# A change to a kernel

A Trainium2 kernel in raw Bass. Each change is traced through the code before it is run; then its result is given, and at the end why.

## The inputs

From the reference program:

~~~python
kernel_name = 'mk_conv_attn_hybrid_d4_conv_nchw512_r2_e3ce12'
~~~

The reference program's inputs, by name, type and shape:

~~~text
x: float32 [4, 256, 32, 32]
L0_conv_g_w: float32 [1, 256]
L0_conv_g_b: float32 [1]
L0_conv_theta_w: float32 [1, 256]
L0_conv_theta_b: float32 [1]
L0_conv_phi_w: float32 [1, 256]
L0_conv_phi_b: float32 [1]
L0_conv_w_w: float32 [256, 1]
L0_conv_w_b: float32 [256]
L0_conv_bn_gamma: float32 [256]
L0_conv_bn_beta: float32 [256]
L0_conv_bn_mean: float32 [256]
L0_conv_bn_var: float32 [256]
L0_conv_fc1_w: float32 [32, 256]
L0_conv_fc2_w: float32 [256, 32]
L1_conv_Wq: float32 [256, 256]
L1_conv_Wkv: float32 [512, 256]
L1_conv_Wo: float32 [256, 256]
L1_conv_bo: float32 [256]
L2_attn_ip_w: float32 [256, 256]
L2_attn_ip_b: float32 [256]
L2_attn_fw_ln_g: float32 [2, 256]
L2_attn_fw_ln_b: float32 [2, 256]
L2_attn_fw_slow_w: float32 [2, 776, 256]
L2_attn_fw_out_w: float32 [2, 256, 256]
L2_attn_ff_ln_g: float32 [256]
L2_attn_ff_ln_b: float32 [256]
L2_attn_ff_w1: float32 [1024, 256]
L2_attn_ff_b1: float32 [1024]
L2_attn_ff_w2: float32 [256, 1024]
L2_attn_ff_b2: float32 [256]
L2_ffn_input_patterns: float32 [1024, 256]
L2_ffn_process_input_weights: float32 [512, 1024]
L2_ffn_process_values: float32 [512, 128]
L2_ffn_output_input_weights: float32 [1024, 128]
L2_ffn_output_patterns: float32 [1024, 256]
L3_attn_w_qkv: float32 [256, 768]
L3_attn_conv_w: float32 [8, 8]
L3_attn_conv_b: float32 [8]
L3_attn_bn_gamma: float32 [8]
L3_attn_bn_beta: float32 [8]
L3_attn_w_out: float32 [256, 256]
L3_attn_b_out: float32 [256]
L3_ffn_w1: float32 [8, 256, 512]
L3_ffn_b1: float32 [8, 512]
L3_ffn_w2: float32 [8, 512, 256]
L3_ffn_b2: float32 [8, 256]
L3_ffn_wg: float32 [256, 8]
L3_ffn_bg: float32 [8]
~~~

## The kernel

This version passes the check below. Parts that the changes do not touch are left out, as marked.

~~~python
from contextlib import ExitStack
import concourse.bass as bass
from concourse import mybir
ALU = mybir.AluOpType
ACT = mybir.ActivationFunctionType
AX = mybir.AxisListType
F32 = mybir.dt.float32
P = 128
B, C, HW = 4, 256, 1024
T = B * HW
CH = C // P
GROUP = 512
NG = T // GROUP
TILE = 128
NT = T // TILE
HEADS, DH = 8, 32
# ... lines 17 to 24 left out
        self.eng, self.sem, self.n = eng, sem, 0
# ... lines 26 to 42 left out
class Core:
    def __init__(self, nc, ctx, d):
        self.nc, self.ctx, self.d, self.sems = nc, ctx, d, []
        self.X = self.sb("X", [P, CH, T])
# ... lines 47 to 52 stand in the diff
    def sb(self, name, shape, ctx=None):
        return (ctx or self.ctx).enter_context(self.nc.sbuf_tensor(name, shape, F32))
    def sem(self, name):
        self.sems.append(self.nc.alloc_semaphore(name=name))
        return self.sems[-1]
# ... lines 58 to 64 left out
    def const(self, name, lo=0, hi=P):
        return self.K[lo:hi, CONST[name], :]
    def load_table(self, act, func):
        act.activation(self.warm[:, self.warmed:self.warmed + 1], self.K[:, 0, 0:1], func)
# ... lines 69 to 87 stand in the diff
    W = 14
    R = 32
    with ExitStack() as ctx:
        sb = lambda n, s: k.sb(n, s, ctx)
        rep = sb("c_rep", [P, 3, CH, P])
        rep_b = sb("c_rep_b", [P, 3])
        fc1 = sb("c_fc1", [P, CH, R])
        fc2 = sb("c_fc2", [R, C])
        wv = sb("c_wv", [P, CH, C])
        wo = sb("c_wo", [P, CH, C])
# ... lines 98 to 119 left out
        s_w, s_map, s_th, s_pool, s_fc1, s_hid, s_fc2, s_exp, s_gst, s_gavg, s_gvar, s_gsd, s_pg, s_joint = (
# ... lines 121 to 140 stand in the diff
                        for q in range(3):
# ... lines 142 to 159 left out
                def average(b):
                    pe.wait_ge(s_gst, b + 1)
                    at = 16 + 2 * CH * b
                    pe.matmul(bank[6][:, at:at + 2 * CH], k.const("gn_avg"), gs[:, b, :],
# ... lines 164 to 169 stand in the diff
                    squeeze(b - 1)
                    average(b - 2)
                squeeze(B - 1)
# ... lines 173 to 178 stand in the diff
                    for o in range(CH):
                        for n in range(2):
                            for h in range(CH):
                                mm = pe.matmul(bank[base + 2 * o + n][:, 0:2 * W * W],
                                               w[:, h, P * o:P * o + P],
                                               src[:, h, 2 * n:2 * n + 2, :].rearrange("p b w -> p (b w)"),
                                               start=(h == 0), stop=(h == CH - 1))
# ... lines 186 to 192 stand in the diff
                    act.wait_ge(s_map, b + 1)
# ... lines 194 to 225 left out
            @block.vector
# ... lines 227 to 232 stand in the diff
                own.done(dve.tensor_tensor(inv[:, 1, :], inv[:, 0, :], vec("bn_gamma"), ALU.mult))
                own.done(dve.tensor_tensor(inv[:, 2, :], inv[:, 1, :], vec("w_w"), ALU.mult))
                own.done(dve.tensor_scalar(inv[:, 2, :], inv[:, 2, :], 1.0 / HW, None, ALU.mult))
# ... lines 236 to 242 stand in the diff
                        own.done(dve.scalar_tensor_tensor(J[:, :], bank[3 * n + 1][:, :], rep_b[:, 1:2],
# ... lines 244 to 320 left out
                            last = dve.tensor_tensor(v, v, o, ALU.add)
# ... lines 322 to 328 stand in the diff
        sq = k.sb(f"{name}_sq", [P, SET, CH, GROUP], ctx)
# ... lines 330 to 343 stand in the diff
            @block.tensor
            def _(pe):
                def mean(g):
# ... lines 347 to 400 left out
            def _(dve):
# ... lines 402 to 425 left out
                for g in range(SET, NG):
# ... lines 427 to 445 stand in the diff
        quarter = lambda j: slice(32 * j, 32 * j + 32)
        part = lambda j: slice(HALF * (j % 2), HALF * (j % 2) + HALF)
        pair = lambda j: slice(64 * (j // 2), 64 * (j // 2) + 64)
# ... lines 449 to 464 stand in the diff
                    for h in range(CH):
                        mm = pe.matmul(bank[o], w[:, h, P * o:P * o + P], to[:, h, GROUP * g:GROUP * g + GROUP],
                                       start=(h == 0), stop=(h == CH - 1))
                    mm.then_inc(s_mm, 1)
# ... lines 469 to 492 left out
                def spread_roots(s):
                    pe.wait_ge(s_rstd, s + 1)
                    if s:
                        pe.wait_ge(s_out, 2 * s)
                    for j in (0, 2, 1, 3):
                        mm = pe.matmul(bank[6 + j // 2][:, part(j)],
# ... lines 499 to 518 stand in the diff
            def _(act):
                k.load_table(act, ACT.Sqrt)
                act.wait_ge(s_eps, 1)
# ... lines 522 to 542 left out
                if shift is not None:
                    act.wait_ge(s_shift, NG * CH)
            @block.vector
            def _(dve):
                def take(g, o):
# ... lines 548 to 554 stand in the diff
                    if add:
                        dve.scalar_tensor_tensor(ap, bank[o], k.vec(bias, o) if bias else 0.0, ap,
                                                 ALU.add, ALU.add).then_inc(s_ev, 1)
# ... lines 558 to 575 left out
                for t in range(NS + 2):
# ... lines 577 to 587 left out
                    if t >= 2:
# ... lines 589 to 614 stand in the diff
                            if f >= 4:
                                pe.wait_ge(s_relu, i * 2 * FT + u * FT + f - 3)
                            for h in range(CH):
                                mm = pe.matmul(bank[f % 4][:, :], w1[:, h, P * f:P * f + P],
                                               H[:, h, bass.ds(i * 2 * GROUP + u * GROUP, GROUP)],
                                               start=(h == 0), stop=(h == CH - 1))
                            mm.then_inc(s_up, 1)
                        pe.wait_ge(s_relu, i * 2 * FT + (u + 1) * FT)
                        pe.wait_ge(s_out, i * 4 + 2 * u + 2)
                        for o in range(CH):
                            for f in range(FT):
                                mm = pe.matmul(bank[4 + 2 * u + o][:, :], w2[:, f, P * o:P * o + P],
                                               hid[:, u, f, :], start=(f == 0), stop=(f == FT - 1))
# ... lines 628 to 634 stand in the diff
                            act.wait_ge(s_up, i * 2 * FT + u * FT + f + 1)
                            act.activation(hid[:, u, f, :], bank[f % 4][:, :], ACT.Relu,
                                           bias=b1[:, f:f + 1]).then_inc(s_relu, 1)
            @block.vector
            def _(dve):
                k.credit(dve, s_out, 4)
                with dve.Fori(0, NG // 2) as i:
                    for u in range(2):
                        for o in range(CH):
                            dve.wait_ge(s_down, i * 4 + 2 * u + o + 1)
                            to = Y[:, o, bass.ds(i * 2 * GROUP + u * GROUP, GROUP)]
                            dve.scalar_tensor_tensor(to, bank[4 + 2 * u + o][:, :], k.vec("ff_b2", o), to,
                                                     ALU.add, ALU.add).then_inc(s_out, 1)
                            dve.wait_ge(s_out, i * 4 + 2 * u + o + 5)
                            sum_to = k.X[:, o, bass.ds(i * 2 * GROUP + u * GROUP, GROUP)]
                            dve.tensor_tensor(sum_to, sum_to, to, ALU.add).then_inc(s_x, 1)
# ... lines 651 to 664 stand in the diff
# ... lines 665 to 667 left out
        tr = sb("tr", [P, 3, 2, TILE])
        compact = lambda n: sb(n, [P, HEADS, DH])
        l8, l8t, bg, loff, z1, z2, tt, z3, l2 = (compact(n) for n in "l8 l8t bg loff z1 z2 tt z3 l2".split())
        qm = sb("qm", [P, HEADS, DH])
# ... lines 672 to 675 left out
        r0, rk = sb("r0", [P, HEADS, 2, DH]), sb("rk", [P, HEADS, 2, DH])
# ... lines 677 to 685 stand in the diff
# ... lines 686 to 688 left out
        place = lambda g, j: 4 * (j % 2) + 2 * g + j // 2
# ... lines 690 to 703 left out
# ... lines 704 to 710 stand in the diff
                    if inv:
                        sp.wait_ge(s_qm, v + 1)
                        sp.dma_start(there(v, 2), qm[:, :, :].rearrange("p h j -> p (h j)")).then_inc(s_om, 16)
# ... lines 714 to 752 left out
            def _(pe):
# ... lines 754 to 823 left out
                def body(i, new, inv, sol, rec):
# ... lines 825 to 917 left out
                    if new:
# ... lines 919 to 925 stand in the diff
                def spread(to, of, scale, sig, at=rows):
# ... lines 927 to 985 left out
            def _(dve):
# ... lines 987 to 1091 left out
                        solved(s)
# ... lines 1093 to 1114 stand in the diff
    NJ = LANES * (EACH + max(SET_OUT))
    lane = lambda j: j % LANES
    turn_of = lambda j: j // LANES - SET_OUT[lane(j)]
    real = lambda j: 0 <= j < NJ and 0 <= turn_of(j) < EACH
    layer = lambda j: turn_of(j) % 3
# ... lines 1120 to 1130 stand in the diff
        total = sb("total", [P, LANES, 2])
# ... lines 1132 to 1139 left out
        at = sb("at", [P, 2]); mine = sb("mine", [P, 2, 8]); best = sb("best", [P, 2, 8]); kth = sb("kth", [P, 2, 2])
# ... lines 1141 to 1149 stand in the diff
# ... lines 1150 to 1169 left out
        middle = lambda l: 2 * LAYERS[l][1] - 1 - LAYERS[l][0]
# ... lines 1171 to 1183 stand in the diff
                def begin(j):
                    pool.wait_ge(s_g, n_act(j - 1, 1))
# ... lines 1186 to 1220 left out
            def _(pe):
# ... lines 1222 to 1273 left out
                def to_result(s):
# ... lines 1275 to 1280 left out
                    pe.wait_ge(s_tc, n_turn(s, 1))
                    for h in range(CH):
                        for c in range(N_OUT // P):
                            mm = pe.matmul(bank[2][:, 2 * TILE * h:2 * TILE * h + 2 * TILE], w_out[:, c, P * h:P * h + P],
# ... lines 1285 to 1294 stand in the diff
                            scores(s, 1)
# ... lines 1296 to 1461 left out
        def _(pe):
            for u in range(2):
                mm = pe.matmul(k.bank[0][0:1, 0:1], unsure[:, u:u + 1], k.const("one")[:, 0:1], start=(u == 0),
                               stop=(u == 1))
            mm.then_inc(s_sum, 1)
        @block.vector
        def _(dve):
            dve.wait_ge(s_sum, 1)
            dve.tensor_copy(flag[:, :], k.bank[0][0:1, 0:1]).then_inc(s_flag, 1)
            dve.wait_ge(s_flag, 1)
@stage
def search_stage(k, H):
    nc, d = k.nc, k.d
    TAKEN = -(2.0 ** 100)
    N_IN, N_PROC, N_OUT, D_PV = 1024, 512, 1024, 128
    K_IN, K_PROC, K_OUT = 128, 64, 128
    with ExitStack() as ctx:
        sb = lambda n, s: k.sb(f"ps_{n}", s, ctx)
        w_in = sb("w_in", [P, CH, N_IN])
        w_proc = sb("w_proc", [P, N_IN // P, N_PROC])
        w_val = sb("w_val", [P, N_PROC // P, D_PV])
        w_oi = sb("w_oi", [P, N_OUT])
        w_out = sb("w_out", [P, N_OUT // P, C])
        stage = sb("stage", [P, CH, TILE])
# ... lines 1486 to 1488 left out
        ex = sb("ex", [P, N_PROC]); tot = sb("tot", [P, 2])
# ... lines 1490 to 1494 left out
        with nc.Block() as block:
            @block.sync
            def _(sp):
                for to, n in ((w_in, "pt_in"), (w_proc, "pt_proc"), (w_val, "pt_val"), (w_out, "pt_out")):
                    sp.dma_start(to[:, :, :], d[n]).then_inc(s_w, 16)
                sp.dma_start(w_oi[:, :], d["pt_oi"]).then_inc(s_w, 16)
            @block.gpsimd
            def _(pool):
                with pool.Fori(0, NT) as i:
                    pool.wait_ge(s_a, i + 1)
                    pool.tensor_copy(stage[:, :, :], H[:, :, bass.ds(i * TILE, TILE)]).then_inc(s_staged, 1)
# ... lines 1506 to 1552 left out
            def _(act):
                flat = lambda ap: ap.rearrange("p b n -> p (b n)")
                k.credit(act, s_go, 1)
                with act.Fori(0, NT) as i:
                    act.wait_ge(s_a, i + 2)
                    act.activation(acts[:, :], flat(psum[:, 0:2, :]), ACT.Gelu).then_inc(s_g, 1)
                    act.wait_ge(s_t, i + 1)
                    act.activation(flat(keptT[:, :, :]), flat(psum[:, 2:4, :]), ACT.Copy).then_inc(s_tc, 1)
                    act.wait_ge(s_p, i + 1)
                    act.activation(acts[:, 0:N_PROC], bank[4], ACT.Gelu).then_inc(s_gp, 1)
                    act.wait_ge(s_top, i + 1)
                    act.activation(ex[:, :], acts[:, 0:N_PROC], ACT.Exp, bias=top[:, 0:1]).then_inc(s_ex, 1)
                    act.wait_ge(s_tp, i + 1)
                    act.activation(flat(keptT[:, 0:4, :]), bank[5], ACT.Copy).then_inc(s_tpc, 1)
                    act.wait_ge(s_ag, i + 1)
                    act.activation(agg[:, :], bank[6][:, 0:TILE], ACT.Copy).then_inc(s_agc, 1)
                    act.wait_ge(s_o, i + 1)
                    act.activation(acts[:, :], flat(psum[:, 0:2, :]), ACT.Gelu).then_inc(s_go, 1)
                    act.wait_ge(s_to, i + 1)
                    act.activation(flat(keptT[:, :, :]), flat(psum[:, 2:4, :]), ACT.Copy).then_inc(s_toc, 1)
            @block.vector
            def _(dve):
# ... lines 1575 to 1583 left out
                with dve.Fori(0, NT) as i:
# ... lines 1585 to 1602 left out
                    dve.wait_ge(s_y, i + 1)
                    dve.tensor_copy(H[:, :, bass.ds(i * TILE, TILE)],
# ... lines 1605 to 1611 stand in the diff
    NB = HW // QB
    MT = HW // P
    NPAIR = HEADS // 2
    TI = NB * NQ
# ... lines 1616 to 1626 stand in the diff
        qd = sb("qd", [P, 2, NPAIR, 2, QT_])
        ex = sb("ex", [P, 2, HW])
        nm = sb("nm", [P, 2]); rsum = sb("rsum", [P, 2]); rinv = sb("rinv", [P, 2])
        mix = sb("mix", [P, 2, HEADS * QT_])
        Aq = sb("Aq", [P, 2, HW])
# ... lines 1632 to 1648 stand in the diff
        flat2 = lambda ap: ap.rearrange("p b n -> p (b n)")
# ... lines 1650 to 1662 stand in the diff
                    sp.dma_start(to, zero[:, :].unsqueeze(1).broadcast_to(to.shape)).then_inc(s_zeroed, 16)
                sp.wait_ge(s_zeroed, 16 * len(rows_in))
            @block.gpsimd
            def _(pool):
                def masked(b, i, u):
                    pool.wait_ge(s_s, b * TI + i + 1)
                    src = q[:, :, bass.ds(i * QT_, QT_)].unsqueeze(2).broadcast_to([P, NPAIR, 2, QT_])
                    pool.tensor_tensor(qd[:, u, :, :, :], src,
                                       qmask[:, :, :].unsqueeze(1).broadcast_to([P, NPAIR, 2, QT_]),
                                       ALU.mult).then_inc(s_qd, 1)
                def weights(b, i, u):
                    pool.wait_ge(s_rinv, b * TI + i + 1)
# ... lines 1675 to 1681 stand in the diff
                    pool.wait_ge(s_v, b + 1)
                    pool.tensor_copy(hb[:, :, :], H[:, :, bass.ds(b * HW, HW)]).then_inc(s_hb, 1)
                    pool.wait_ge(s_q_act, b * 8 + 8)
                    pool.wait_ge(s_q_dve, b * 8 + 8)
# ... lines 1686 to 1691 left out
                    for u in range(2):
# ... lines 1693 to 1699 stand in the diff
                with pe.Fori(0, B) as b:
                    def project():
                        pe.wait_ge(s_hb, b + 1)
# ... lines 1703 to 1849 left out
# ... lines 1850 to 1856 stand in the diff
                dve.wait_ge(s_run, 1)
                with dve.Fori(0, B) as b:
                    def maxima(i, u):
                        dve.wait_ge(s_s, b * TI + i + 3)
# ... lines 1861 to 1938 left out
                for h in range(CH):
                    for b in range(B):
                        to = H[:, h, HW * b:HW * b + HW]
# ... lines 1942 to 1948 stand in the diff
    NH = 2
    TPH = NT // NH
    NS = TPH * 2 + E
    S = NS * NH
    I32, U32 = mybir.dt.int32, mybir.dt.uint32
    rows_out = [nc.dram_tensor(f"ex_rows_out{hh}", (NS * P, C), F32).ap() for hh in range(NH)]
    with ExitStack() as ctx:
# ... lines 1956 to 1964 stand in the diff
        mask = sb("mask", [P, NH, TPH, E])
        ping = sb("ping", [P, TPH, E]); pong = sb("pong", [P, TPH, E])
        over = sb("over", [P, E, TPH])
        cnt = sb("cnt", [P, 4, E]); past = sb("past", [P, NS, E]); ends = sb("ends", [P, NS]); place = sb("place", [P, TPH])
        owner = ctx.enter_context(nc.sbuf_tensor("ex_owner", [P, S], I32))
        at = ctx.enter_context(nc.sbuf_tensor("ex_at", [P, 2, NT], U32))
        gate = sb("gate", [P, 2, NT])
        m1 = sb("m1", [P, TPH]); gs = sb("gs", [P, TPH])
        xs = sb("xs", [P, 4, C]); xt = sb("xt", [P, 2, CH, P])
# ... lines 1974 to 1982 stand in the diff
        s_x, s_st, s_got = ([k.sem(f"s_ex_{n}{r}") for r in range(4)] for n in ("x", "st", "got"))
        bank = k.bank
        NJ = NS // 4
        def home(i):
            if i < TPH:
                return tok[:, i, :]
            return H[:, (i - TPH) // 8, C * ((i - TPH) % 8):C * ((i - TPH) % 8) + C]
# ... lines 1990 to 1998 stand in the diff
                def load(hh, s, r):
                    sp.dma_start(xs[:, r, :], rows_in[hh][bass.ds(s * P, P), :]).then_inc(s_x[r], 16)
# ... lines 2001 to 2003 left out
                for hh in range(NH):
# ... lines 2005 to 2011 left out
                    with sp.Fori(1, NJ) as j:
                        for r in range(4):
                            sp.wait_ge(s_xt, j * 4 + (hh * NS + r - 3))
                            load(hh, j * 4 + r, r)
# ... lines 2016 to 2021 stand in the diff
                    pool.wait_ge(s_place, hh + 1)
                    for i in range(TPH * hh, TPH * hh + TPH):
                        pool.wait_ge(s_ttc, i + 1)
# ... lines 2025 to 2040 left out
                for i in range(TPH, NT):
                    pool.wait_ge(s_acc, TPH if i < TPH + 4 else i - 3)
# ... lines 2043 to 2049 stand in the diff
                            t = (hh * 4 + q) * 512
# ... lines 2051 to 2138 left out
            def _(act):
                for hh in range(NH):
                    act.wait_ge(s_lt, hh + 1)
                    act.activation(lt[:, hh, :], bank[4 + hh], ACT.Copy).then_inc(s_ltc, 1)
                for hh in range(NH):
                    act.wait_ge(s_sub, hh + 1)
                    act.activation(ge[:, TPH * hh:TPH * hh + TPH, :], cmp_[:, :, :], ACT.Exp).then_inc(s_exp, 1)
                    for i in range(TPH * hh, TPH * hh + TPH):
                        act.wait_ge(s_tt, i + 1)
                        act.activation(home(i), bank[i % 4][:, 0:C], ACT.Copy).then_inc(s_ttc, 1)
                act.wait_ge(s_wz, 64)
                act.wait_ge(s_place, 2)
                with act.Fori(0, S // 2) as j:
                    for u in range(2):
                        s = j * 2 + u
                        e = act.value_load(owner[0:1, bass.ds(s, 1)], min_val=0, max_val=E - 1)
                        act.wait_ge(s_turn, s + 1)
                        for f in range(FT):
                            last = act.activation(ht[:, u, f, :], bank[4 + u][:, P * f:P * f + P], ACT.Relu,
                                                  bias=b1[:, bass.ds(e, 1), f])
                        last.then_inc(s_relu, 1)
# ... lines 2160 to 2166 stand in the diff
                    l, g, m = lg[:, mine, :], ge[:, mine, :], mask[:, hh, :, :]
                    dve.wait_ge(s_lg, hh + 1)
# ... lines 2169 to 2287 left out
                        add(i - 1)
# ... lines 2289 to 2331 stand in the diff
    same = lambda n: i // n == j // n
# ... lines 2333 to 2387 left out
    num = np.stack([np.arange(8), np.arange(8) + 0.5])
# ... lines 2389 to 2409 left out
    num = np.concatenate([np.arange(16) * 128, np.arange(40)])
# ... lines 2411 to 2426 left out
~~~

## The check

Each version is built for the chip and then run in the instruction-level simulator with its race detector on. The run must end, and the outputs must be finite and agree with the reference within bounds. A version can fail by a data race, a semaphore race, a deadlock, NaN or inf, wrong values, a read of memory that it has not written, or a refusal by the build. The simulator fills memory that was never written with NaN and refuses most reads of bytes that still belong to an earlier tile.

## Change 1, to the kernel above

~~~diff
--- before.py
+++ after.py
@@ -47,6 +47,8 @@
         self.K = self.sb("K", [P, len(CONST), P])
         self.V = self.sb("V", [P, len(VEC), CH])
         self.warm = self.sb("warm", [P, 32])
+        self.dense_w = self.sb("dense_w", [P, CH, C])
+        self.flag = ctx.enter_context(nc.sbuf_tensor("flag", [1, 1], mybir.dt.int32))
         self.warmed = 0
         self.psum = ctx.enter_context(nc.psum_tensor("psum", [P, 8, 512], F32))
         self.bank = [self.psum[:, i, :] for i in range(8)]
@@ -69,19 +71,11 @@
         self.warmed += 1
     def vec(self, name, half):
         return self.V[:, VEC[name], half:half + 1]
-@stage
-def load_stage(k):
-    nc, d = k.nc, k.d
-    s = k.sem("s_loaded")
-    with nc.Block() as block:
-        @block.sync
-        def _(sp):
-            sp.dma_start(k.K[:, :, :], d["const"]).then_inc(s, 16)
-            sp.dma_start(k.V[:, :, :], d["vec"]).then_inc(s, 16)
-            for h in range(CH):
-                sp.dma_start(k.X[:, h, :].rearrange("p (b n) -> p b n", b=B),
-                             d["x"][:, P * h:P * h + P, :].rearrange("b p n -> p b n")).then_inc(s, 16)
-            sp.wait_ge(s, 16 * (2 + CH))
+def load_ahead(sp, sem, ahead):
+    for to, there in ahead:
+        sp.dma_start(to, there).then_inc(sem, 16)
+    if ahead:
+        sp.wait_ge(sem, 16 * len(ahead))
 @stage
 def conv_stage(k):
     nc, d, X = k.nc, k.d, k.X
@@ -121,20 +115,33 @@
             k.sem("s_c_" + n) for n in "w map th pool fc1 hid fc2 exp gst gavg gvar gsd pg joint".split())
         s_var, s_std, s_vps, s_vm, s_ops, s_om, s_dch = (
             k.sem("s_c_" + n) for n in "var std vps vm ops om dch".split())
+        s_const, s_fc, s_attn = (k.sem("s_c_" + n) for n in "const fc attn".split())
+        s_x = [k.sem(f"s_c_x{b}") for b in range(B)]
         bank = k.bank
         with nc.Block() as block:
             @block.sync
             def _(sp):
+                def image(b):
+                    for h in range(CH):
+                        sp.dma_start(X[:, h, b * HW:b * HW + HW], d["x"][b, P * h:P * h + P, :]).then_inc(s_x[b], 16)
                 sp.dma_start(rep[:, :, :, :], d["rep"]).then_inc(s_w, 16)
+                image(0)
                 sp.dma_start(rep_b[:, :], d["rep_b"]).then_inc(s_w, 16)
-                sp.dma_start(fc1[:, :, :], d["fc1"]).then_inc(s_w, 16)
-                sp.dma_start(fc2[:, :], d["fc2"]).then_inc(s_w, 16)
-                sp.dma_start(wv[:, :, :], d["wv"]).then_inc(s_w, 16)
-                sp.dma_start(wo[:, :, :], d["wo"]).then_inc(s_w, 16)
+                sp.dma_start(k.V[:, :, :], d["vec"]).then_inc(s_const, 16)
+                sp.dma_start(k.K[:, :, :], d["const"]).then_inc(s_const, 16)
+                image(1)
+                sp.dma_start(fc1[:, :, :], d["fc1"]).then_inc(s_fc, 16)
+                sp.dma_start(fc2[:, :], d["fc2"]).then_inc(s_fc, 16)
+                image(2)
+                image(3)
+                sp.dma_start(wv[:, :, :], d["wv"]).then_inc(s_attn, 16)
+                sp.dma_start(wo[:, :, :], d["wo"]).then_inc(s_attn, 16)
+                sp.wait_ge(s_const, 32)
             @block.tensor
             def _(pe):
-                pe.wait_ge(s_w, 96)
+                pe.wait_ge(s_w, 32)
                 def maps(b):
+                    pe.wait_ge(s_x[b], 16 * CH)
                     if b:
                         pe.wait_ge(s_joint, b)
                     for n in range(2):
@@ -164,6 +171,8 @@
                               start=True, stop=True).then_inc(s_gavg, 1)
                 maps(0)
                 maps(1)
+                pe.wait_ge(s_fc, 32)
+                pe.wait_ge(s_const, 32)
                 squeeze(0)
                 for b in range(2, B):
                     maps(b)
@@ -173,6 +182,7 @@
                 average(B - 2)
                 average(B - 1)
                 pe.wait_ge(s_pg, B)
+                pe.wait_ge(s_attn, 32)
                 for src, w, sig, base, ready in ((pg, wv, s_vps, 0, None), (vm, wo, s_ops, 4, s_vm)):
                     if ready is not None:
                         pe.wait_ge(ready, 4)
@@ -186,7 +196,7 @@
                             mm.then_inc(sig, 1)
             @block.scalar
             def _(act):
-                act.wait_ge(s_w, 96)
+                act.wait_ge(s_w, 32)
                 act.wait_ge(s_var, 1)
                 act.activation(inv[:, 1, :], inv[:, 0, :], ACT.Sqrt).then_inc(s_std, 1)
                 def take(b):
@@ -227,6 +237,7 @@
             def _(dve):
                 own = Steps(dve, s_dch)
                 vec = lambda n: k.V[:, VEC[n], :]
+                dve.wait_ge(s_const, 32)
                 dve.tensor_scalar(inv[:, 0, :], vec("bn_var"), EPS, None, ALU.add).then_inc(s_var, 1)
                 dve.wait_ge(s_std, 1)
                 own.done(dve.reciprocal(inv[:, 0, :], inv[:, 1, :]))
@@ -236,7 +247,7 @@
                 own.done(dve.tensor_tensor(inv[:, 3, :], vec("w_b"), vec("bn_mean"), ALU.subtract))
                 own.done(dve.tensor_tensor(inv[:, 3, :], inv[:, 3, :], inv[:, 1, :], ALU.mult))
                 own.done(dve.tensor_tensor(inv[:, 3, :], inv[:, 3, :], vec("bn_beta"), ALU.add))
-                dve.wait_ge(s_w, 96)
+                dve.wait_ge(s_w, 32)
                 def joint(b):
                     dve.wait_ge(s_th, b + 1)
                     for n in range(2):
@@ -322,7 +333,7 @@
                 last.then_inc(s_dch, 1)
                 dve.wait_ge(s_dch, own.n + 1)
 @stage
-def norm_stage(k, name, src, dst, gain=None, shift=None):
+def norm_stage(k, name, src, dst, gain=None, shift=None, ahead=()):
     nc = k.nc
     SET = NG // 2
     with ExitStack() as ctx:
@@ -330,14 +341,17 @@
         std = k.sb(f"{name}_std", [P, 2, GROUP], ctx)
         rstd = k.sb(f"{name}_rstd", [P, 2, GROUP], ctx)
         eps = k.sb(f"{name}_eps", [P, 1], ctx)
-        s_eps, s_mean, s_cen, s_sq, s_msq, s_std, s_rstd, s_bc, s_out, s_shift = (
-            k.sem(f"s_{name}_{n}") for n in "eps mean cen sq msq std rstd bc out shift".split())
+        s_eps, s_mean, s_cen, s_sq, s_msq, s_std, s_rstd, s_bc, s_out, s_shift, s_next = (
+            k.sem(f"s_{name}_{n}") for n in "eps mean cen sq msq std rstd bc out shift next".split())
         bank = k.bank
         at = lambda ap, g: ap[:, :, GROUP * g:GROUP * g + GROUP]
         both = lambda ap: ap.unsqueeze(1).broadcast_to([P, CH, GROUP])
         quarter = lambda j: slice(32 * j, 32 * j + 32)
         wide = lambda g: bank[4 + g % SET]
         with nc.Block() as block:
+            @block.sync
+            def _(sp):
+                load_ahead(sp, s_next, ahead)
             @block.gpsimd
             def _(pool):
                 pool.memset(eps[:, :], EPS).then_inc(s_eps, 1)
@@ -427,19 +441,19 @@
                     scale(g)
                 dve.wait_ge(s_out, NG)
 @stage
-def dense_norm_stage(k, name, dst, to, w_dram=None, bias=None, add=None, gain=None, shift=None):
+def dense_norm_stage(k, name, dst, to, dense=True, bias=None, add=None, gain=None, shift=None, ahead=()):
     nc = k.nc
     NS, HALF = NG // 2, GROUP // 2
+    w = k.dense_w
     with ExitStack() as ctx:
-        w = k.sb(f"{name}_w", [P, CH, C], ctx)
         sq = k.sb(f"{name}_sq", [P, 2, CH, GROUP], ctx)
         mrow = k.sb(f"{name}_mrow", [P, 2, HALF], ctx)
         std = k.sb(f"{name}_std", [P, 2, HALF], ctx)
         rstd = k.sb(f"{name}_rstd", [P, 2, HALF], ctx)
         eps = k.sb(f"{name}_eps", [P, 1], ctx)
-        s_w, s_eps, s_mm, s_ev, s_mq, s_mrow, s_bm, s_cen, s_sq, s_msq, s_std, s_rstd, s_br, s_out, s_shift = (
+        s_next, s_eps, s_mm, s_ev, s_mq, s_mrow, s_bm, s_cen, s_sq, s_msq, s_std, s_rstd, s_br, s_out, s_shift = (
             k.sem(f"s_{name}_{n}")
-            for n in "w eps mm ev mq mrow bm cen sq msq std rstd br out shift".split())
+            for n in "next eps mm ev mq mrow bm cen sq msq std rstd br out shift".split())
         bank = k.bank
         at = lambda ap, g: ap[:, :, GROUP * g:GROUP * g + GROUP]
         both = lambda ap: ap.unsqueeze(1).broadcast_to([P, CH, GROUP])
@@ -449,16 +463,14 @@
         with nc.Block() as block:
             @block.sync
             def _(sp):
-                if w_dram is not None:
-                    sp.dma_start(w[:, :, :], w_dram).then_inc(s_w, 16)
-                    sp.wait_ge(s_w, 16)
+                load_ahead(sp, s_next, ahead)
             @block.gpsimd
             def _(pool):
                 pool.memset(eps[:, :], EPS).then_inc(s_eps, 1)
             @block.tensor
             def _(pe):
-                def dense(g, o):
-                    if w_dram is None or g >= NG:
+                def multiply(g, o):
+                    if not dense or g >= NG:
                         return
                     if g:
                         pe.wait_ge(s_ev, 2 * (g - 1) + o + 1)
@@ -499,20 +511,18 @@
                                        k.const("ident")[pair(j), 32 * j:32 * j + 1].broadcast_to([64, P]),
                                        rstd[pair(j), s % 2, :], start=True, stop=True)
                     mm.then_inc(s_br, 1)
-                if w_dram is not None:
-                    pe.wait_ge(s_w, 16)
                 pe.wait_ge(s_eps, 1)
                 for t in range(NS + 2):
-                    dense(2 * t, 0)
+                    multiply(2 * t, 0)
                     if 1 <= t <= NS:
                         means(t - 1)
-                    dense(2 * t, 1)
+                    multiply(2 * t, 1)
                     if 1 <= t <= NS:
                         spread_means(t - 1)
                     if t >= 2:
                         spread_roots(t - 2)
-                    dense(2 * t + 1, 0)
-                    dense(2 * t + 1, 1)
+                    multiply(2 * t + 1, 0)
+                    multiply(2 * t + 1, 1)
                     if 1 <= t <= NS:
                         squares(t - 1)
             @block.scalar
@@ -548,7 +558,7 @@
                     if g >= NG:
                         return
                     ap = at(dst, g)[:, o, :]
-                    if w_dram is None:
+                    if not dense:
                         dve.tensor_tensor(ap, ap, at(to, g)[:, o, :], ALU.add).then_inc(s_ev, 1)
                         return
                     dve.wait_ge(s_mm, 2 * g + o + 1)
@@ -589,26 +599,21 @@
                         scale(2 * t - 3)
                 dve.wait_ge(s_out, NG)
 @stage
-def ffn_stage(k, H, Y):
-    nc, d = k.nc, k.d
+def ffn_stage(k, H, Y, weights, ahead):
+    nc = k.nc
+    w1, w2, b1 = weights
     FF = 1024
     FT = FF // P
     with ExitStack() as ctx:
-        w1 = k.sb("ff_w1", [P, CH, FF], ctx)
-        w2 = k.sb("ff_w2", [P, FT, C], ctx)
-        b1 = k.sb("ff_b1", [P, FT], ctx)
         hid = k.sb("ff_hid", [P, 2, FT, GROUP], ctx)
-        s_w, s_up, s_relu, s_down, s_out, s_x = (k.sem(f"s_ff_{n}") for n in "w up relu down out x".split())
+        s_next, s_up, s_relu, s_down, s_out, s_x = (k.sem(f"s_ff_{n}") for n in "next up relu down out x".split())
         bank = k.bank
         with nc.Block() as block:
             @block.sync
             def _(sp):
-                sp.dma_start(w1[:, :, :], d["ff_w1"]).then_inc(s_w, 16)
-                sp.dma_start(w2[:, :, :], d["ff_w2"]).then_inc(s_w, 16)
-                sp.dma_start(b1[:, :], d["ff_b1"]).then_inc(s_w, 16)
+                load_ahead(sp, s_next, ahead)
             @block.tensor
             def _(pe):
-                pe.wait_ge(s_w, 48)
                 with pe.Fori(0, NG // 2) as i:
                     for u in range(2):
                         for f in range(FT):
@@ -628,7 +633,6 @@
                             mm.then_inc(s_down, 1)
             @block.scalar
             def _(act):
-                act.wait_ge(s_w, 48)
                 with act.Fori(0, NG // 2) as i:
                     for u in range(2):
                         for f in range(FT):
@@ -651,14 +655,13 @@
                 dve.wait_ge(s_out, 2 * NG + 4)
                 dve.wait_ge(s_x, 2 * NG)
 @stage
-def fast_weight_stage(k, layer, H):
+def fast_weight_stage(k, layer, H, w, ahead):
     nc, d = k.nc, k.d
     n_ = f"fw{layer}"
     QKN = 2 * C
     LEN = TILE // B
     with ExitStack() as ctx:
         sb = lambda n, s: k.sb(f"{n_}_{n}", s, ctx)
-        w = sb("w", [P, CH, 3 * C + HEADS])
         stage = sb("stage", [P, CH, TILE])
         mx = sb("mx", [P, 16]); sm = sb("sm", [P, 16]); rs = sb("rs", [P, 16])
         dif = sb("dif", [P, QKN]); ex = sb("ex", [P, QKN])
@@ -677,9 +680,9 @@
         pu = sb("pu", [P, HEADS, DH]); pk = sb("pk", [P, C]); pkt = sb("pkt", [P, C])
         U = sb("U", [P, HEADS, DH])
         M = sb("M", [P, 2, 2, 2, DH])
-        names = ("w staged pj0 pj1 dif exp qk tr trc ga gb bg l8 qm lo t l2 tt z nt y r0 ap rk pu pt ptc "
+        names = ("next staged pj0 pj1 dif exp qk tr trc ga gb bg l8 qm lo t l2 tt z nt y r0 ap rk pu pt ptc "
                  "o ra u ui m fin hold okk oq om late zero in zx go dch").split()
-        (s_w, s_staged, s_pj0, s_pj1, s_dif, s_exp, s_qk, s_tr, s_trc, s_ga, s_gb, s_bg, s_l8, s_qm, s_lo,
+        (s_next, s_staged, s_pj0, s_pj1, s_dif, s_exp, s_qk, s_tr, s_trc, s_ga, s_gb, s_bg, s_l8, s_qm, s_lo,
          s_t, s_l2, s_tt, s_z, s_nt, s_y, s_r0, s_ap, s_rk, s_pu, s_pt, s_ptc,
          s_o, s_ra, s_u, s_ui, s_m, s_fin, s_hold, s_okk, s_oq, s_om, s_late, s_zero, s_in, s_zx, s_go, s_dch) = (k.sem(f"s_{n_}_{n}") for n in names)
         bank, psum = k.bank, k.psum
@@ -704,7 +707,7 @@
         with nc.Block() as block:
             @block.sync
             def _(sp):
-                sp.dma_start(w[:, :, :], d[f"slow{layer}"]).then_inc(s_w, 16)
+                load_ahead(sp, s_next, ahead)
                 there = lambda i, n: away[bass.ds(i, 1), :, n, :].rearrange("o p c -> p (o c)")
                 def body(i, new, inv, sol, rec):
                     v, s = i - 1, i - 2
@@ -919,7 +922,6 @@
                         pe.wait_ge(s_ga, i + 1)
                         pe.sem_inc(s_go, 1)
                         gram(1, s_gb)
-                pe.wait_ge(s_w, 16)
                 bodies(body, pe)
             @block.scalar
             def _(act):
@@ -1093,22 +1095,26 @@
                 dve.memset(M[:, :, :, :, :].rearrange("p b s g e -> p (b s g e)"), 0.0).then_inc(s_m, 1)
                 bodies(body, dve, own.clear)
 def fast_weight_layer(k, H):
+    d = k.d
     with ExitStack() as ctx:
         Y = k.sb("Y", [P, CH, T], ctx)
-        norm_stage(k, "ln2", k.X, H)
-        dense_norm_stage(k, "ip", Y, H, k.d["ip"], bias="ip_b", gain="fw_g0", shift="fw_b0")
-        fast_weight_stage(k, 0, H)
-        dense_norm_stage(k, "fo0", Y, H, k.d["fo0"], add=True, gain="ff_g", shift="ff_b")
-        ffn_stage(k, H, Y)
+        slow = k.sb("fw_w", [P, CH, 3 * C + HEADS], ctx)
+        w1, w2, b1 = k.sb("ff_w1", [P, CH, 1024], ctx), k.sb("ff_w2", [P, 8, C], ctx), k.sb("ff_b1", [P, 8], ctx)
+        norm_stage(k, "ln2", k.X, H, ahead=[(k.dense_w[:, :, :], d["ip"])])
+        dense_norm_stage(k, "ip", Y, H, bias="ip_b", gain="fw_g0", shift="fw_b0", ahead=[(slow[:, :, :], d["slow0"])])
+        fast_weight_stage(k, 0, H, slow, ahead=[(k.dense_w[:, :, :], d["fo0"])])
+        dense_norm_stage(k, "fo0", Y, H, add=True, gain="ff_g", shift="ff_b",
+                         ahead=[(w1[:, :, :], d["ff_w1"]), (w2[:, :, :], d["ff_w2"]), (b1[:, :], d["ff_b1"])])
+        ffn_stage(k, H, Y, (w1, w2, b1), ahead=[(slow[:, :, :], d["slow1"])])
         norm_stage(k, "lnf1", Y, H, "fw_g1", "fw_b1")
-        fast_weight_stage(k, 1, H)
-    dense_norm_stage(k, "fo1", k.X, H, k.d["fo1"], add=True)
+        fast_weight_stage(k, 1, H, slow, ahead=[(k.dense_w[:, :, :], d["fo1"])])
 @stage
-def pattern_stage(k, H, unsure):
+def pattern_stage(k, H, unsure, weights):
     nc, d = k.nc, k.d
     FAR = 2.0 ** 100
-    N_IN, N_PROC, N_OUT, D_PV = 1024, 512, 1024, 128
+    N_IN, N_PROC, N_OUT = 1024, 512, 1024
     LAYERS = ((N_IN, 128, 2), (N_PROC, 64, 2), (N_OUT, 128, 3))
+    w_in, w_proc, w_val, w_oi, w_out = weights
     LANES = 4
     SET_OUT = (2, 1, 0, 2)
     EACH = 3 * NT // 2 // LANES
@@ -1120,11 +1126,6 @@
     tile = lambda j, u: 2 * (LANES * (turn_of(j) // 3) + lane(j)) + u
     with ExitStack() as ctx:
         sb = lambda n, s: k.sb(f"pt_{n}", s, ctx)
-        w_in = sb("w_in", [P, CH, N_IN])
-        w_proc = sb("w_proc", [P, N_IN // P, N_PROC])
-        w_val = sb("w_val", [P, N_PROC // P, D_PV])
-        w_oi = sb("w_oi", [P, N_OUT])
-        w_out = sb("w_out", [P, N_OUT // P, C])
         start = sb("start", [P, 3, 2, 6])
         num = sb("num", [P, 2, 8])
         acts = sb("acts", [P, LANES, 2, N_IN])
@@ -1141,9 +1142,9 @@
         edge = sb("edge", [P, 2]); here = sb("here", [P, 2, 7]); ties = sb("ties", [P, 2, 8]); doubt = sb("doubt", [P, 2, 8])
         top = sb("top", [P, 2]); ex = sb("ex", [P, 2, N_PROC]); tot = sb("tot", [P, 2, 2])
         agg = sb("agg", [P, 2, TILE])
-        (s_w, s_num, s_a, s_g, s_k, s_t, s_tc, s_ag, s_agc, s_y, s_yc, s_cnt, s_begun, s_trial, s_top, s_ex,
+        (s_num, s_a, s_g, s_k, s_t, s_tc, s_ag, s_agc, s_y, s_yc, s_cnt, s_begun, s_trial, s_top, s_ex,
          s_dch, s_pch) = (k.sem(f"s_pt_{n}") for n in (
-             "w num a g k t tc ag agc y yc cnt begun trial top ex dch pch").split())
+             "num a g k t tc ag agc y yc cnt begun trial top ex dch pch").split())
         bank, psum = k.bank, k.psum
         flat = lambda ap: ap.rearrange("p b n -> p (b n)")
         FIRST, IN, PROC, OUT = -1, 0, 1, 2
@@ -1171,13 +1172,8 @@
         with nc.Block() as block:
             @block.sync
             def _(sp):
-                sp.dma_start(w_in[:, :, :], d["pt_in"]).then_inc(s_w, 16)
                 sp.dma_start(start[:, :, :, :], d["pt_start"]).then_inc(s_num, 16)
                 sp.dma_start(num[:, :, :], d["pt_num"]).then_inc(s_num, 16)
-                sp.wait_ge(s_w, 16)
-                for to, n in ((w_proc, "pt_proc"), (w_val, "pt_val"), (w_out, "pt_out")):
-                    sp.dma_start(to[:, :, :], d[n]).then_inc(s_w, 16)
-                sp.dma_start(w_oi[:, :], d["pt_oi"]).then_inc(s_w, 16)
             @block.gpsimd
             def _(pool):
                 own = Steps(pool, s_pch)
@@ -1285,10 +1281,7 @@
                                            keptT[:, c, :, :].rearrange("p u t -> p (u t)"), start=(c == 0),
                                            stop=(c == N_OUT // P - 1))
                     mm.then_inc(s_y, 1)
-                pe.wait_ge(s_w, 16)
                 for s in SLOTS:
-                    if s == LANES * min(SET_OUT) + 5:
-                        pe.wait_ge(s_w, 80)
                     if turned(s) == FIRST:
                         if makes(s):
                             scores(s, 0)
@@ -1605,7 +1598,7 @@
                                     bank[7][:, 0:CH * TILE].rearrange("p (h t) -> p h t", h=CH)).then_inc(s_x, 1)
                 dve.wait_ge(s_x, NT)
 @stage
-def head_mixing_stage(k, H, rows_in):
+def head_mixing_stage(k, H, rows_in, weights, ahead):
     nc, d = k.nc, k.d
     QT_, QB = 16, 128
     NQ = QB // QT_
@@ -1616,11 +1609,7 @@
     SCALE = float(DH) ** -0.5
     with ExitStack() as ctx:
         sb = lambda n, s: k.sb(f"hm_{n}", s, ctx)
-        w = sb("w", [P, CH, 2 * C])
-        wq = sb("wq", [P, CH, NPAIR, 64])
-        wcol = sb("wcol", [P, HEADS])
-        wrow = sb("wrow", [P, CH, HEADS])
-        qmask = sb("qmask", [P, 2, QT_])
+        w, wq, wcol, wrow, qmask, cbcol, lane = weights
         kron = sb("kron", [P, HEADS, QT_])
         hb = sb("hb", [P, CH, HW])
         q = sb("q", [P, NPAIR, HW]); kt = sb("kt", [P, NPAIR, 512]); v = sb("v", [P, MT, C])
@@ -1632,17 +1621,15 @@
         A = sb("A", [P, MT, HEADS, QB])
         junk = sb("junk", [P, HW])
         ssq = sb("ssq", [P, B * TI]); ssum = sb("ssum", [P, 1])
-        cbcol = sb("cbcol", [P, 1])
-        lane = sb("lane", [P, CH, P])
         sums = sb("sums", [P, 1])
         plus = sb("plus", [P, HW])
         hsum = sb("hsum", [P, B, CH])
         st = sb("st", [P, 8, CH]); toff = sb("toff", [P, CH, B])
         zero = sb("zero", [P, C])
         s_zero, s_zeroed = k.sem("s_hm_zero"), k.sem("s_hm_zeroed")
-        names = ("w kron hb q q_act q_dve k k_ev v v_ev hs vs qd s nm ex rinv mix aq cp sq run t ac pv pv_ev "
+        names = ("next kron hb q q_act q_dve k k_ev v v_ev hs vs qd s nm ex rinv mix aq cp sq run t ac pv pv_ev "
                  "tot var sd dch pch").split()
-        (s_w, s_kron, s_hb, s_q, s_q_act, s_q_dve, s_k, s_k_ev, s_v, s_v_ev, s_hs, s_vs, s_qd, s_s, s_nm, s_ex, s_rinv,
+        (s_next, s_kron, s_hb, s_q, s_q_act, s_q_dve, s_k, s_k_ev, s_v, s_v_ev, s_hs, s_vs, s_qd, s_s, s_nm, s_ex, s_rinv,
          s_mix, s_aq, s_cp, s_sq, s_run, s_t, s_ac, s_pv, s_pv_ev, s_tot, s_var, s_sd, s_dch, s_pch) = (
              k.sem(f"s_hm_{n}") for n in names)
         bank, psum = k.bank, k.psum
@@ -1650,13 +1637,7 @@
         with nc.Block() as block:
             @block.sync
             def _(sp):
-                sp.dma_start(wq[:, :, :, :], d["hm_wq"]).then_inc(s_w, 16)
-                sp.dma_start(w[:, :, :], d["hm_w"]).then_inc(s_w, 16)
-                sp.dma_start(wcol[:, :], d["hm_wcol"]).then_inc(s_w, 16)
-                sp.dma_start(wrow[:, :, :], d["hm_wrow"]).then_inc(s_w, 16)
-                sp.dma_start(qmask[:, :, :], d["hm_qmask"]).then_inc(s_w, 16)
-                sp.dma_start(cbcol[:, :], d["hm_cbcol"]).then_inc(s_w, 16)
-                sp.dma_start(lane[:, :, :], d["hm_lane"]).then_inc(s_w, 16)
+                load_ahead(sp, s_next, ahead)
                 sp.wait_ge(s_zero, 1)
                 for half in rows_in:
                     to = half.rearrange("(n p) c -> p n c", p=P)
@@ -1675,7 +1656,6 @@
                     pool.tensor_tensor(mix[:, u, :], kron[:, :, :].rearrange("p g n -> p (g n)"),
                                        rinv[:, u:u + 1].broadcast_to([P, HEADS * QT_]), ALU.mult).then_inc(s_mix, 1)
                 pool.memset(zero[:, :], 0.0).then_inc(s_zero, 1)
-                pool.wait_ge(s_w, 112)
                 pool.wait_ge(s_kron, 1)
                 k.credit(pool, s_s, 2)
                 with pool.Fori(0, B) as b:
@@ -1693,7 +1673,6 @@
                         weights(b, TI - 2 + u, u)
             @block.tensor
             def _(pe):
-                pe.wait_ge(s_w, 112)
                 k.credit(pe, s_v, 1)
                 k.credit(pe, s_pv_ev, 2)
                 k.credit(pe, s_cp, 1)
@@ -1850,7 +1829,6 @@
             @block.vector
             def _(dve):
                 own = Steps(dve, s_pch)
-                dve.wait_ge(s_w, 112)
                 dve.tensor_tensor(kron[:, :, :], k.const("mkron").rearrange("p (g n) -> p g n", g=HEADS),
                                   wcol[:, :].unsqueeze(2).broadcast_to([P, HEADS, QT_]), ALU.mult).then_inc(s_kron, 1)
                 dve.memset(sums[:, :], 0.0).then_inc(s_run, 1)
@@ -1942,7 +1920,7 @@
                         own.mark(dve.tensor_scalar(to, to, st[:, 5, h:h + 1], toff[:, h, b:b + 1], ALU.mult, ALU.add))
                 own.sync()
 @stage
-def expert_stage(k, H, rows_in):
+def expert_stage(k, H, rows_in, weights, out):
     nc, d, X = k.nc, k.d, k.X
     E, F = 8, 512
     FT = F // P
@@ -1956,9 +1934,8 @@
         sb = lambda n, s: k.sb(f"ex_{n}", s, ctx)
         w1 = sb("w1", [P, E, CH, F]); w2 = sb("w2", [P, E, FT, C])
         b1 = sb("b1", [P, E, FT]); b2 = sb("b2", [P, E, C])
-        wg = sb("wg", [P, CH, 32]); lt = sb("lt", [P, NH, 512]); bg = sb("bg", [P, E])
-        num = sb("num", [P, TPH + NS])
-        before = sb("before", [P, P])
+        wg, bg, num, before = weights
+        lt = sb("lt", [P, NH, 512])
         tok = sb("tok", [P, TPH, C])
         lg = sb("lg", [P, NT, E]); ge = sb("ge", [P, NT, E])
         rank = sb("rank", [P, TPH, E]); cmp_ = sb("cmp", [P, TPH, E])
@@ -1974,9 +1951,9 @@
         hs = sb("hs", [P, 2, F]); ht = sb("ht", [P, 2, FT, P])
         ys = sb("ys", [P, 4, C])
         got = sb("got", [P, 4, 2, C]); acc = sb("acc", [P, 2, C])
-        names = ("w wz lt ltc lg sub exp mask pre place tt ttc sent0 sent1 xt xtc up h turn relu down y half acc fold "
+        names = ("wz stored lt ltc lg sub exp mask pre place tt ttc sent0 sent1 xt xtc up h turn relu down y half acc fold "
                  "out dch").split()
-        (s_w, s_wz, s_lt, s_ltc, s_lg, s_sub, s_exp, s_mask, s_pre, s_place, s_tt, s_ttc, s_sent0, s_sent1, s_xt,
+        (s_wz, s_stored, s_lt, s_ltc, s_lg, s_sub, s_exp, s_mask, s_pre, s_place, s_tt, s_ttc, s_sent0, s_sent1, s_xt,
          s_xtc, s_up, s_h, s_turn, s_relu, s_down, s_y, s_half, s_acc, s_fold, s_out, s_dch) = (
              k.sem(f"s_ex_{n}") for n in names)
         s_sent = (s_sent0, s_sent1)
@@ -1990,9 +1967,6 @@
         with nc.Block() as block:
             @block.sync
             def _(sp):
-                for to, n in ((wg[:, :, :], "ex_wg"), (bg[:, :], "ex_bg"), (num[:, :], "ex_num"),
-                              (before[:, :], "ex_before")):
-                    sp.dma_start(to, d[n]).then_inc(s_w, 16)
                 for to, n in ((b2[:, :, :], "ex_b2"), (b1[:, :, :], "ex_b1"), (w1[:, :, :, :], "ex_w1"),
                               (w2[:, :, :, :], "ex_w2")):
                     sp.dma_start(to, d[n]).then_inc(s_wz, 16)
@@ -2016,6 +1990,12 @@
                             keep(hh, j * 4 + (r - 4), r)
                 for r in range(4):
                     keep(NH - 1, NS - 4 + r, r)
+                parts = [(b, 0, HW) for b in range(B - 1)] + [(B - 1, 0, HW // 2), (B - 1, HW // 2, HW)]
+                for b, lo, hi in parts:
+                    sp.wait_ge(s_out, (b * HW + hi) // P + 1)
+                    for h in range(CH):
+                        sp.dma_start(out[b, P * h:P * h + P, lo:hi], X[:, h, b * HW + lo:b * HW + hi]).then_inc(s_stored, 16)
+                sp.wait_ge(s_stored, 16 * CH * len(parts))
             @block.gpsimd
             def _(pool):
                 for hh in range(NH):
@@ -2043,7 +2023,6 @@
                     gather(i, i % 4)
             @block.tensor
             def _(pe):
-                pe.wait_ge(s_w, 64)
                 def logits(hh):
                     for h in range(CH):
                         for q in range(4):
@@ -2160,7 +2139,6 @@
             @block.vector
             def _(dve):
                 own = Steps(dve, s_dch)
-                dve.wait_ge(s_w, 64)
                 wide = lambda ap: ap.unsqueeze(2).broadcast_to([P, TPH, E])
                 def route(hh):
                     mine = slice(TPH * hh, TPH * hh + TPH)
@@ -2289,43 +2267,51 @@
                 add(NT - 1)
                 dve.wait_ge(s_out, NT + 1)
 def pattern_layer(k, H):
+    d = k.d
     with ExitStack() as ctx:
         unsure = k.sb("unsure", [P, 2], ctx)
-        flag = ctx.enter_context(k.nc.sbuf_tensor("flag", [1, 1], mybir.dt.int32))
-        pattern_stage(k, H, unsure)
+        flag = k.flag
+        with ExitStack() as held:
+            sb = lambda n, s: k.sb(f"pt_{n}", s, held)
+            weights = (sb("w_in", [P, CH, 1024]), sb("w_proc", [P, 8, 512]), sb("w_val", [P, 4, 128]), sb("w_oi", [P, 1024]),
+                       sb("w_out", [P, 8, C]))
+            w_in, w_proc, w_val, w_oi, w_out = weights
+            dense_norm_stage(k, "fo1", k.X, H, add=True,
+                             ahead=[(w_in[:, :, :], d["pt_in"]), (w_proc[:, :, :], d["pt_proc"]),
+                                    (w_val[:, :, :], d["pt_val"]), (w_oi[:, :], d["pt_oi"]), (w_out[:, :, :], d["pt_out"])])
+            pattern_stage(k, H, unsure, weights)
         unsure_stage(k, unsure, flag)
         rows = k.nc.values_load(flag[:, :], min_val=0, max_val=2 ** 20)
         with k.nc.If(rows > 0):
             k.nc.all_engine_barrier()
             norm_stage(k, "ln3s", k.X, H)
             search_stage(k, H)
-    dense_norm_stage(k, "ln4", k.X, H)
-@stage
-def store_stage(k, out, src=None):
-    nc = k.nc
-    s = k.sem("s_stored")
-    src = k.X if src is None else src
-    with nc.Block() as block:
-        @block.sync
-        def _(sp):
-            for h in range(CH):
-                sp.dma_start(out[:, P * h:P * h + P, :].rearrange("b p n -> p b n"),
-                             src[:, h, :].rearrange("p (b n) -> p b n", b=B)).then_inc(s, 16)
-            sp.wait_ge(s, 16 * CH)
 def program(nc, d, out):
     with ExitStack() as ctx:
         k = Core(nc, ctx, d)
-        load_stage(k)
         conv_stage(k)
         H = k.sb("H", [P, CH, T])
         fast_weight_layer(k, H)
         pattern_layer(k, H)
         slots = NT + 8
         rows_in = [nc.dram_tensor(f"ex_rows_in{half}", (slots * P, C), F32).ap() for half in range(2)]
-        head_mixing_stage(k, H, rows_in)
-        dense_norm_stage(k, "ho", k.X, H, k.d["hm_out"], bias="b_out", add=True)
-        expert_stage(k, H, rows_in)
-        store_stage(k, out)
+        with ExitStack() as held:
+            sb = lambda n, s: k.sb(f"hm_{n}", s, held)
+            w, wq, wcol = sb("w", [P, CH, 2 * C]), sb("wq", [P, CH, HEADS // 2, 64]), sb("wcol", [P, HEADS])
+            wrow, qmask = sb("wrow", [P, CH, HEADS]), sb("qmask", [P, 2, 16])
+            cbcol, lane = sb("cbcol", [P, 1]), sb("lane", [P, CH, P])
+            dense_norm_stage(k, "ln4", k.X, H, dense=False,
+                             ahead=[(w[:, :, :], d["hm_w"]), (wq[:, :, :, :], d["hm_wq"]), (wcol[:, :], d["hm_wcol"]),
+                                    (wrow[:, :, :], d["hm_wrow"]), (qmask[:, :, :], d["hm_qmask"]),
+                                    (cbcol[:, :], d["hm_cbcol"]), (lane[:, :, :], d["hm_lane"])])
+            head_mixing_stage(k, H, rows_in, (w, wq, wcol, wrow, qmask, cbcol, lane),
+                              ahead=[(k.dense_w[:, :, :], d["hm_out"])])
+        wg, bg = k.sb("ex_wg", [P, CH, 32]), k.sb("ex_bg", [P, 8])
+        num, before = k.sb("ex_num", [P, NT // 2 + slots]), k.sb("ex_before", [P, P])
+        dense_norm_stage(k, "ho", k.X, H, bias="b_out", add=True,
+                         ahead=[(wg[:, :, :], d["ex_wg"]), (bg[:, :], d["ex_bg"]), (num[:, :], d["ex_num"]),
+                                (before[:, :], d["ex_before"])])
+        expert_stage(k, H, rows_in, (wg, bg, num, before), out)
 def constants():
     import numpy as np
     i, j = np.arange(P)[:, None], np.arange(P)[None, :]
~~~

### Trace

1. The hunks in order.
 - Core: adds `dense_w` [128,2,256] (2 KiB a partition) and the persistent int32 `flag`.
 - `load_stage` removed; `load_ahead` added.
 - conv: DMAs split over s_w, s_const, s_fc, s_attn, s_x[0..3]; PE, ACT and DVE waits redone.
 - norm_stage, dense_norm_stage: `ahead` list on SP, s_next; `w` becomes `dense_w`; `w_dram` becomes `dense`.
 - ffn, fast_weight: weights from outside, s_w waits dropped.
 - fast_weight_layer: holds `slow`, `w1`, `w2`, `b1`, passes the ahead lists.
 - pattern: five weights loaded in fo1; s_w dropped.
 - head_mixing: seven weights loaded in ln4; s_w dropped.
 - expert: wg, bg, num, before loaded in ho; store of X moved in, s_stored.
 - pattern_layer, program: rewired; `store_stage` removed.

2. conv counts. s_w gets rep and rep_b: 2·16 = 32, and PE, ACT and DVE wait 32. s_const: `vec` and `const`, 32. s_fc: 32. s_attn: 32. s_x[b]: CH = 2 DMAs, 32, and `pe.wait_ge(s_x[b], 16 * CH)` is 32. Every wait is for the full sum, so the DMA page's warning about an intermediate count while two DMAs share a semaphore does not bite; the Trainium skill says on that page that only the full increments mean landed data.

3. Who reads K and V before they land? DVE's first V read, `vec("bn_var")`, follows `dve.wait_ge(s_const, 32)`. ACT never waits s_const. Its order is s_w, then `act.wait_ge(s_var, 1)`, and s_var is raised by the DVE op issued after the s_const wait. Thus anything ACT does later is behind K and V. PE uses `gn_avg` in `average`, called only after its own `pe.wait_ge(s_const, 32)`. maps(0) and maps(1) come before that wait; the printed head of `maps` runs two n and three q, matching the three `rep` weights; its inner lines are left out.

4. Who reads X before it lands? PE: maps(0) waits s_x[0], maps(1) s_x[1], the loop 2 and 3. ACT's take is behind `act.wait_ge(s_map, b + 1)`, DVE's joint(b) behind s_th. The chain s_x → PE → s_map → ACT → s_th → DVE covers image b. Lines 194 to 225 and 244 to 320 are left out. fc1 and fc2 are used by squeeze(0) after s_fc; wv and wo in the last loop after s_attn.

5. Can conv deadlock? SP issues all DMAs without waiting until the end. PE in maps(1) waits s_joint 1, which needs DVE with s_const, s_w, s_th; none needs PE past maps(1). SP waits only s_const at the end, but PE waits on every other load semaphore, so no load outlives the block.

6. dense_w over time: ip loaded in ln2, read in ip; fo0 loaded in fast_weight 0, read in fo0; fo1 loaded in fast_weight 1, read in fo1; hm_out loaded in head_mixing, read in ho. Does a load overlap a read? norm_stage and fast_weight do not touch dense_w, and each dense stage's DVE ends with `dve.wait_ge(s_out, NG)`, behind the matmuls it consumed. ip's own ahead is `slow`, not dense_w. ln4 has dense=False and `multiply` returns at once, so its stale dense_w goes unread. Each load is waited by SP, e.g. fo0: 3·16 = 48.

7. slow and ffn weights: slow0 loaded in ip, read in fast_weight 0; slow1 loaded in ffn, after fast_weight 0; lnf1 follows with an empty list, where `load_ahead` emits nothing. w1, w2 and b1 are loaded in fo0 and used in ffn. `slow` shape 3C + HEADS equals the removed `w`.

8. Semaphore name lists. dense: "next eps mm …" against s_next, s_eps. norm: next last in both. fast_weight and head_mixing: first name replaced in both. pattern: first dropped in both. expert: "wz stored lt" against s_wz, s_stored, s_lt. All aligned. The weights tuples (w, wq, wcol, wrow, qmask, cbcol, lane) and (w_in, w_proc, w_val, w_oi, w_out) unpack in packing order. num was TPH + NS = 16 + 40 = 56; now NT//2 + slots = 16 + 40 = 56.

9. The branch. Every engine loads `flag` by `values_load`, then may skip the If. Could SP run ahead into ln4 and DMA hm weights over flag or unsure? flag now sits in Core memory, never reused. unsure was read by the PE matmul that precedes the flag copy. pt weights are freed before search_stage, which has its own ps_ weights. That hazard is shut by the new home of flag.

10. The pt weights land in fo1 on bytes freed from Y and `slow`. Their readers ended in an earlier block; many lines of fast_weight are left out.

11. The moved store. SP waits s_out ≥ (b·1024 + hi)/128 + 1: 9, 17, 25, then 29, 33. DVE's last line is `dve.wait_ge(s_out, NT + 1)` = 33, so 33 is reached. One count of 33 is beyond the 32 tiles; taken first, 9 means tiles 0 to 7 done, columns 0 to 1023, exactly image 0; 29 means tiles 0 to 27, columns to 3583, the half image. Taken last, each wait is only stricter. The add body is left out. Later adds touch other columns.

12. Does the store starve anything? It stands after the final `keep`, formerly SP's last line, so no load or keep is delayed. s_stored: 2·5·16 = 160, awaited. Shapes: out[b, 128 rows, lo:hi] against X[:, h, same length].

13. Space in expert, bytes: X, H, w1, w2 131072; b1, b2 8320; gate weights 1024; lt 4096; tok 16384; lg to over 5632; cnt to place 1632; owner, at, gate, m1, gs 960; xs, xt 6144; hs, ht 8192; ys 4096; got 8192; acc 2048. Sum 197792, with dense_w 199840. Against about 208 KiB there remain about 13,000 for K, V, warm: about 25 const entries. CONST's length is left out; growth over the passing code is 2 KiB. fast_weight grows by about 18 KiB over X, H, Y (96 KiB) and scratch of 1 to 3 KiB arrays, far from the limit on what is printed.

14. Weighing: no printed access lacks an order, and no count falls short. The riskiest new access is the SP read of X during the adds, closed by the s_out thresholds 9 to 33; next is conv's K and V read by PE and DVE, closed by s_const. What remains is in left-out lines. The forecast is a pass.

Verdict before the run: it passes the check (chance of passing: 83 in 100).

### Result

The version passed the check. It also gave the right result on a Trainium2 chip.

## Why change 1 passed

A near version failed with a data race:

~~~text
RaceCondition: Single-core race (core 0)
WRITE(hm_w) without proper synchronization with prior op READ(flag) which is Activation_sequencer instruction #3373, but this WRITE is only synchronized with Activation_sequencer instructions through #3371. The current op is SDMA packets on HWDGE queue of SP (qSPDynamicHW) engines 0,1,2,3,4,5,6,7,8,9,10,11,12,13,14,15 (#287 on engine 0).
Prior Instruction I-14051 : ACT TensorLoad out=[R[Activation_tmp_load_flag_14049]] in=[dt.int32@flag_set:[[1, 1], [1, 1]]] 
[cut]
~~~

From that version to this one:

~~~diff
--- before.py
+++ after.py
@@ -49,4 +49,5 @@
         self.warm = self.sb("warm", [P, 32])
         self.dense_w = self.sb("dense_w", [P, CH, C])
+        self.flag = ctx.enter_context(nc.sbuf_tensor("flag", [1, 1], mybir.dt.int32))
         self.warmed = 0
         self.psum = ctx.enter_context(nc.psum_tensor("psum", [P, 8, 512], F32))
@@ -2270,5 +2271,5 @@
     with ExitStack() as ctx:
         unsure = k.sb("unsure", [P, 2], ctx)
-        flag = ctx.enter_context(k.nc.sbuf_tensor("flag", [1, 1], mybir.dt.int32))
+        flag = k.flag
         with ExitStack() as held:
             sb = lambda n, s: k.sb(f"pt_{n}", s, held)
~~~

The place that broke nearby is the entry to `ln4`. `values_load(flag[:, :], ...)` gives engines a load of `flag`, and no semaphore follows it. The only printed barrier, `k.nc.all_engine_barrier()`, sits inside `k.nc.If(rows > 0)`. Next, `ln4` runs `load_ahead`, whose `sp.dma_start(to, there)` comes before any wait, so SP can write as soon as it gets there.

In the near version `flag` came from the `ExitStack` of `pattern_layer`. That scope closed before `program` allocated `hm_w`. The message names both sides: the SP DMA's `WRITE(hm_w)` against the prior `READ(flag)`, ACT's `TensorLoad` I-14051. The write was synchronized with ACT only through #3371, while the read is #3373.

Now `self.flag` belongs to `Core` and lives until the program ends, so the two names cannot share bytes. The deciding rule, from message and code: bytes freed while another engine's last read is unordered may not be reused by an early DMA.

In the kernel before the change, `ln4` ran at the end of `pattern_layer`, after the `with` that held `flag` had closed, but without `w_dram` it issued no DMA, and the head weights were loaded only in the following stage. The `all_engine_barrier` in `end_stage`, at the end of `ln4`, ordered the read by then.

The trace in hindsight. The forecast was right, and step 9 decided it: it asked whether SP could run ahead and write over `flag`, and closed that with the new home in `Core`. Step 14 ranks the store of X as the riskiest access, though the near failure was at `flag`.

Step 6 says "norm_stage and fast_weight do not touch dense_w". Their SP blocks do write it through `load_ahead`: `ip` in ln2, `fo0` and `fo1` in the fast-weight stages. The step's opening list has this right.

Recounted sums hold: 197792, 199840 and 160. Steps 4, 10, 11 and 13 leaned on left-out lines, and step 10 guessed whose freed bytes the `pt` weights take. The pass settles those doubts in the simulator, and the chip gave the right result.

To carry over. When weight loads move into an earlier stage with no wait before them, check each buffer freed just before: the last read on every engine, register loads for a branch included, must be ordered before the DMA or the buffer must outlive it.
